# A change to a kernel

A Trainium2 kernel in raw Bass. Each change is traced through the code before it is run; then its result is given, and at the end why.

## The inputs

From the reference program:

~~~python
kernel_name = 'mk_gnn_preln_d2_gnn_r32_90ce99'
~~~

The reference program's inputs, by name, type and shape:

~~~text
x: float32 [3125, 128]
src: int32 [53125]
dst: int32 [53125]
edge_attr_64: float32 [53125, 64]
edge_weight: float32 [53125]
L0_gnn_W_lin: float32 [128, 128]
L0_gnn_b_lin: float32 [128]
L0_gnn_W_edge: float32 [64, 128]
L0_gnn_b_edge: float32 [128]
L1_gnn_W1: float32 [128, 128]
L1_gnn_b1: float32 [128]
L1_gnn_W2: float32 [128, 128]
L1_gnn_b2: float32 [128]
~~~

## The kernel

This version passes the check below. Parts that the changes do not touch are left out, as marked.

~~~python
from contextlib import ExitStack
import concourse.bass as bass
from concourse import mybir
F32 = mybir.dt.float32
BF16 = mybir.dt.bfloat16
I32 = mybir.dt.int32
ALU = mybir.AluOpType
ACT = mybir.ActivationFunctionType
P = 128
BANK = 512
def build_graph_layers(nc, x, src, dst, edge_attr, edge_weight, W_lin, b_lin, W_edge, b_edge,
                       W1, b1, W2, b2, out):
    N, D = x.shape
    E, DE = edge_attr.shape
    T = -(-N // P)
    NP = T * P
    NR = N - (T - 1) * P
    OFF = NP - N
    C = -(-E // P)
    ER = E - (C - 1) * P
    K = 4
    PL = C // K
    LROW = K * P
    LR = E - (PL - 1) * LROW
    DX = DE + 2
    NB = -(-NP // BANK)
    EPS = 1e-5
    assert C % K == 0 and PL <= P and D == P and DX <= P
    TC = T + 1
    MX = 5
    REC = DE + 4
    ROW = DE + MX
    LEAD = (PL - 1) // 16 * 16
    NREC = 4
    STG = 4
    NSTG = 4
    UNIT = STG * NSTG
    UNITS = C // UNIT
    assert C % UNIT == 0 and T % NREC == 1
    table = nc.dram_tensor("node_table", [NP, D], F32, kind="Internal").ap()
    records = nc.dram_tensor("records", [T * P * TC, REC], F32, kind="Internal").ap()
    wmat = nc.dram_tensor("wmat", [NP, N], F32, kind="Internal").ap()
    with ExitStack() as ctx:
        def sb(name, shape, dt=F32):
            return ctx.enter_context(nc.sbuf_tensor(name, shape, dt))
        def sem(name):
            return ctx.enter_context(nc.semaphore(name))
        def psum(name, shape, dt=F32):
            return ctx.enter_context(nc.psum_tensor(name, shape, dt))
# ... lines 50 to 65 left out
        rec = sb("rec", [P, NREC, TC, REC])
# ... lines 67 to 85 left out
        zeros = sb("zeros", [P, BANK])
# ... lines 87 to 95 left out
        dhiB = sb("dhiB", [P, C], BF16)
        cumB = sb("cumB", [T, C], BF16)
        before = sb("before", [P, C])
        bad = sb("bad", [P, 4])
# ... lines 100 to 102 left out
        far = sb("far", [P, 1])
# ... lines 104 to 140 left out
        list_pads = sem("list_pads")
        zeros_set = sem("zeros_set")
        first_meta = sem("first_meta")
        pads_set = sem("pads_set")
        pos_ready = sem("pos_ready")
        meta_kept = sem("meta_kept")
        lists_taken = sem("lists_taken")
        edge_w_t = sem("edge_w_t")
        first_part = sem("first_part")
        rest_ready = sem("rest_ready")
        second_part = sem("second_part")
        ln_shift = sem("ln_shift")
        ident_set = sem("ident_set")
        pool_consts = sem("pool_consts")
        consts = sem("consts")
        spread_set = sem("spread_set")
        zeros_first = sem("zeros_first")
        zeros_rest = sem("zeros_rest")
        bias_sum = sem("bias_sum")
        lists_f = sem("lists_f")
        lists_t = sem("lists_t")
        hi_ready = sem("hi_ready")
        oh_src_ready = sem("oh_src_ready")
        oh_dst_ready = sem("oh_dst_ready")
        tot_done = sem("tot_done")
        cum_ready = sem("cum_ready")
        rank_done = sem("rank_done")
        rank_taken = sem("rank_taken")
        pairs_done = sem("pairs_done")
        pairs_copied = sem("pairs_copied")
        count_done = sem("count_done")
# ... lines 172 to 187 left out
        chunk_done = sem("chunk_done")
        stage_in = [sem(f"stage_in{k}") for k in range(NSTG)]
        scattered = [sem(f"scattered{k}") for k in range(NSTG)]
        rec_in = [sem(f"rec_in{k}") for k in range(NREC)]
        ohd_ready = sem("ohd_ready")
# ... lines 193 to 220 left out
        coef_ready = sem("coef_ready")
        deg_safe = sem("deg_safe")
        deg_sqrt = sem("deg_sqrt")
        out_done = sem("out_done")
        dve_chain = sem("dve_chain")
        fast_chain = sem("fast_chain")
        general_chain = sem("general_chain")
        pool_turn = sem("pool_turn")
        HALF = C // 2
        FIRST = 3
        EARLY = (FIRST + 1) * UNIT
        PARTS = ((0, EARLY), (EARLY, C))
        ZFIRST = 6
        G = 5
        PAIRS = [(c, min(C, c + 20 * G)) for c in range(0, C - 20, 20 * G)]
        PAIRS[-1] = (PAIRS[-1][0], C)
        PIECE = 5
        WEIGHED = range(2, TC, 3)
        BY_ACT = TC - len(WEIGHED)
        STORES = 4
        EDGE_ADDS = (4, 8, 12, 16, 20)
        FROM = 3
        ADD = 1
        PIECES = 6 * 2 * 3
        assert NB == 7 and T - 1 == 4 * (NB - 1)
        def pieces_at(j):
            twos = PIECES - (TC - FROM)
            first = max(0, j - FROM) + min(max(0, j - FROM), twos)
            return list(range(first, first + (1 if j - FROM >= twos else 2))) if j >= FROM else []
        def nodes_of(j):
            return NR if j == 0 else P
        def upper_half(ap):
            return ap.bitcast(BF16).rearrange("p (n h) -> p n h", h=2)[:, :, 1]
        banks = [(b * BANK, min(NP, (b + 1) * BANK)) for b in range(NB)]
        def columns_of(t):
            lo, hi = max(0, t * P - OFF), (t + 1) * P - OFF
            cut = min(hi, (lo // BANK + 1) * BANK)
            return [(a, b) for a, b in ((lo, cut), (cut, hi)) if a < b]
        block = ctx.enter_context(nc.Block())
        def group(g):
            return range(4 * g, min(T, 4 * g + 4))
        def weight_tiles(eng, body):
            body(0, 0)
            with eng.Fori(0, (T - 5) // 4) as q:
                for c in range(1, 5):
                    body(q, c)
            for c in range((T - 5) // 4 * 4 + 1, T):
                body(0, c)
        def slot_of(r, c):
            return (c + r * T) % 4
        def sorted_fits(eng):
            eng.wait_ge(flag_ready, 1)
            return eng.value_load(flagI[0:1, 0:1], min_val=0, max_val=1)
        def build_tiles(eng, body):
            for m in range(NREC):
                body(0, m)
            with eng.Fori(1, T // NREC) as q:
                for m in range(NREC):
                    body(q, m)
            body(T // NREC, 0)
        def zero_tile(eng, t, done):
            at = records[t * P * TC:(t + 1) * P * TC, :].rearrange("(p j) r -> p (j r)", p=P)
            eng.dma_start(at.rearrange("p (a r) -> p a r", a=4),
                          zeros[:, 0:TC * REC // 4].unsqueeze(1).broadcast_to([P, 4, TC * REC // 4])).then_inc(done, 16)
        @block.sync
        def _(sp):
            full = (PL - 1) * LROW
            def load_rows(to, a, done):
                sp.dma_start(to[0:LEAD, 0:LROW], a[0:LEAD * LROW].rearrange("(p n) -> p n", n=LROW)).then_inc(done, 16)
                sp.dma_start(to[LEAD:PL - 1, 0:LROW],
                             a[LEAD * LROW:full].rearrange("(p n) -> p n", n=LROW)).then_inc(done, 16)
                sp.dma_start(to[PL - 1:PL, 0:LR], a[full:E].rearrange("(p n) -> p n", p=1)).then_inc(done, 16)
            sp.wait_ge(list_pads, 3)
            load_rows(listI[:, 0, :], src, lists_in)
            load_rows(listI[:, 1, :], dst, lists_in)
            load_rows(listF[:, 2, :], edge_weight, edge_w_in)
# ... lines 297 to 299 left out
            def stage_edges(unit, k):
                row = unit * (UNIT * P) + k * (STG * P)
                sp.dma_start(stage[:, k, :, 0:DE],
                             edge_attr[bass.ds(row, STG * P), :].rearrange("(c p) f -> p c f", p=P)).then_inc(stage_in[k], 16)
            def stage_meta(unit, k):
                sp.dma_start(stage[:, k, :, DE:ROW],
                             metaX[:, bass.ds(unit * UNIT + k * STG, STG), :]).then_inc(stage_in[k], 16)
            for k in range(NSTG):
                stage_edges(0, k)
            sp.wait_ge(pos_ready, 1)
            zeroed = ZFIRST
            for n in range(FIRST):
                for k in range(NSTG):
                    sp.wait_ge(scattered[k], (n + 1) * 16 * STG)
                    stage_edges(n + 1, k)
                    stage_meta(n + 1, k)
                    for t in range(zeroed, min(T, zeroed + 2)):
                        zero_tile(sp, t, zeros_rest)
                    zeroed = min(T, zeroed + 2)
            sp.wait_ge(pos_ready, 2)
            fast = sorted_fits(sp)
            with sp.If(fast):
                def stage_load(unit, k, last=False):
                    if last:
                        at = (C - STG) * P
                        sp.dma_start(stage[:, k, 0:STG - 1, 0:DE],
                                     edge_attr[at:(C - 1) * P, :].rearrange("(c p) f -> p c f", p=P)).then_inc(stage_in[k], 16)
                        sp.dma_start(stage[0:ER, k, STG - 1, 0:DE], edge_attr[(C - 1) * P:E, :]).then_inc(stage_in[k], 16)
                    else:
                        stage_edges(unit, k)
                    stage_meta(unit, k)
                def refill(n, ks):
                    for k in ks:
                        sp.wait_ge(scattered[k], n * (16 * STG) + 16 * STG)
                        stage_load(n + 1, k)
                def next_units(first, end):
                    with sp.If(first < end):
                        with sp.Fori(first, end) as n:
                            refill(n, range(NSTG))
                def unit(t):
                    return sp.value_load(unitI[0:1, bass.ds(t, 1)], min_val=0, max_val=UNITS - 2)
                def load_records(t, m):
                    sp.wait_ge(rec_free, t + 1)
                    at = records[bass.ds(t * (P * TC), P * TC), :].rearrange("(p j) r -> p j r", p=P)
                    sp.dma_start(rec[:, m, :, :], at).then_inc(rec_in[m], 16)
                def tile_records(t, m):
                    first, end = unit(t), unit(t + 1)
                    with sp.If(first < end):
                        next_units(first, end - 1)
                        held = sp.value_load(heldI[0:1, bass.ds(t, 1)], min_val=1, max_val=NSTG)
                        for k in range(NSTG):
                            refill(end - 1, [k])
                            with sp.If(held == k + 1):
                                load_records(t, m)
                    with sp.Else():
                        load_records(t, m)
                with sp.Fori(0, (T - 3) // NREC) as q:
                    for m in range(NREC):
                        tile_records(q * NREC + m, m)
                for t in range((T - 3) // NREC * NREC, T - 3):
                    tile_records(t, t % NREC)
                next_units(unit(T - 3), UNITS - 2)
                ends = [sp.value_load(tailI[0:1, q:q + 1], min_val=1, max_val=2 * NSTG) for q in range(2)]
                for n in range(2 * NSTG):
                    k = n % NSTG
                    sp.wait_ge(scattered[k], (UNITS - 1 + n // NSTG) * 16 * STG)
                    if n < NSTG:
                        stage_load(UNITS - 1, k, last=(k == NSTG - 1))
                    for q, end in enumerate(ends):
                        with sp.If(end == n + 1):
                            load_records(T - 3 + q, (T - 3 + q) % NREC)
                load_records(T - 1, (T - 1) % NREC)
                sp.wait_ge(row_ready, T)
                for n in range(STORES):
                    cols = slice(n * N // STORES, (n + 1) * N // STORES)
                    sp.dma_start(wmat[(T - 1) * P:NP, cols], rows[:, 0, 1, cols]).then_inc(w_out[0], 16)
                sp.wait_ge(sum_done, 1)
                sp.wait_ge(w_out[0], 16 * STORES * (T // 2 + 1))
                for r in range(2):
                    def load_weights(q, c):
                        k = slot_of(r, c)
                        sp.wait_ge(w_used, q * 4 + (c + 1 + r * T))
                        sp.dma_start(wslot[:, k, 0:N], wmat[bass.ds(q * (4 * P) + c * P, P), :]).then_inc(w_in[k], 16)
                    weight_tiles(sp, load_weights)
            with sp.Else():
                sp.wait_ge(zeros_first, 16 * ZFIRST)
                sp.wait_ge(zeros_rest, 16 * (T - ZFIRST))
                for k in range(NSTG):
                    sp.wait_ge(stage_in[k], 32 * FIRST + 16)
                sp.wait_ge(gen_consts, 2)
                with sp.Fori(0, HALF - 1) as i:
                    for k in range(2):
                        sp.wait_ge(chunk_done, 2 * i + k + 1)
                        sp.dma_start(erow[:, k, 0:DE], edge_attr[bass.ds(i * (2 * P) + k * P, P), :]).then_inc(erow_in[k], 16)
                sp.wait_ge(chunk_done, C - 1)
                sp.dma_start(erow[:, 0, 0:DE], edge_attr[(C - 2) * P:(C - 1) * P, :]).then_inc(erow_in[0], 16)
                sp.wait_ge(chunk_done, C)
                sp.dma_start(erow[0:ER, 1, 0:DE], edge_attr[(C - 1) * P:E, :]).then_inc(erow_in[1], 16)
                for r in range(3):
# ... lines 399 to 403 left out
            for g in range(NB):
                sp.wait_ge(rows_done, 2 * NB + g + 1)
                lo, hi = max(1, group(g)[0]), group(g)[-1] + 1
                sp.dma_start(out[lo * P - OFF:hi * P - OFF, :].rearrange("(t p) f -> p t f", p=P), z_sb[:, lo:hi, :]).then_inc(out_done, 16)
                if g == 0:
                    sp.dma_start(out[0:NR, :], z_sb[OFF:P, 0, :]).then_inc(out_done, 16)
            sp.wait_ge(out_done, 16 * (NB + 1))
        @block.gpsimd
        def _(pool):
            tail = LEAD // 32 * 32
            pool.memset(listI[tail:P, 0, LR:LROW + 1], -1 - OFF).then_inc(list_pads, 1)
            pool.memset(listI[tail:P, 1, LR:LROW + 1], N - 1).then_inc(list_pads, 1)
            pool.memset(listF[tail:P, 2, LR:LROW], 0.0).then_inc(list_pads, 1)
            pool.wait_ge(list_pads, 3)
            pool.iota(iotaF[:, :], [[1, P]], base=0, channel_multiplier=0,
                      allow_small_or_imprecise_dtypes=True).then_inc(pool_consts, 1)
            pool.iota(pcol[:, :], [[0, 1]], base=0, channel_multiplier=1,
                      allow_small_or_imprecise_dtypes=True).then_inc(pool_consts, 1)
            pool.memset(zeros[:, :], 0.0).then_inc(zeros_set, 1)
            pool.memset(x_sb[:, 0, :], 0.0).then_inc(pads_set, 1)
            pool.memset(we[:, :], 0.0).then_inc(pads_set, 1)
            pool.memset(ones_col[:, :], 1.0).then_inc(pool_consts, 1)
            pool.memset(metaX[:, :, 0], 1.0).then_inc(pool_consts, 1)
            def scatter(k, c, n=P):
                pool.indirect_dma_start(
                    out=records[:, :], out_offset=bass.IndirectOffsetOnAxis(
                        ap=stage[0:n, k, c, REC:ROW].bitcast(I32), axis=0),
                    in_=stage[0:n, k, c, 0:REC], in_offset=None).then_inc(scattered[k], 16)
            pool.wait_ge(zeros_first, 16 * ZFIRST)
            pool.wait_ge(first_meta, 1)
            for n in range(FIRST):
                for k in range(NSTG):
                    pool.wait_ge(stage_in[k], n * 32 + 16)
                    for c in range(STG):
                        scatter(k, c)
            fast = sorted_fits(pool)
            with pool.If(fast):
                pool.wait_ge(zeros_rest, 16 * (T - ZFIRST))
                with pool.Fori(FIRST, UNITS - 1) as n:
                    for k in range(NSTG):
                        pool.wait_ge(stage_in[k], n * 32 + 16)
                        pool.sem_inc(pool_turn, 1)
                        for c in range(STG):
                            scatter(k, c)
                for k in range(NSTG):
                    pool.wait_ge(stage_in[k], UNITS * 32 - 16 + (16 if k == NSTG - 1 else 0))
                    for c in range(STG):
                        scatter(k, c, ER if k == NSTG - 1 and c == STG - 1 else P)
            with pool.Else():
                pool.iota(iota_n, [[1, NP]], base=OFF, channel_multiplier=0,
                          allow_small_or_imprecise_dtypes=True).then_inc(gen_consts, 1)
                pool.memset(erow[:, :, :], 1.0).then_inc(gen_consts, 1)
                for r in range(3):
                    pool.wait_ge(table_out, 16 * (r + 1))
                    with pool.Fori(0, HALF) as i:
                        for k in range(2):
                            pool.wait_ge(idx_ready, 2 * i + k + 1 + r * C)
                            pool.wait_ge(msg_ready, 2 * i + k + 1 + r * C)
                            pool.sem_inc(pool_turn, 1)
                            pool.indirect_dma_start(
                                out=gath[:, k, :], out_offset=None, in_=table[:, :],
                                in_offset=bass.IndirectOffsetOnAxis(ap=slotI[:, k, :], axis=0)).then_inc(gath_in[k], 16)
        @block.scalar
        def _(act):
            act.wait_ge(ident_set, 1)
            act.activation(spread[:, :, :], ident[0:T, 0:T].unsqueeze(2).broadcast_to([T, T, P]), ACT.Copy).then_inc(spread_set, 1)
            act.wait_ge(zeros_set, 1)
            for t in range(ZFIRST):
                zero_tile(act, t, zeros_first)
            act.dma_start(x_sb[:, 1:T, :], x[NR:N, :].rearrange("(t p) f -> p t f", p=P)).then_inc(x_in, 16)
            act.wait_ge(pads_set, 2)
            act.dma_start(x_sb[OFF:P, 0, :], x[0:NR, :]).then_inc(x_in, 16)
            act.dma_start(wl[:, :], W_lin).then_inc(weights_in, 16)
            act.dma_start(w1[:, :], W1).then_inc(weights_in, 16)
            act.dma_start(w2[:, :], W2).then_inc(weights_in, 16)
            act.dma_start(we[0:DE, :], W_edge).then_inc(weights_in, 16)
            act.dma_start(we[DE:DE + 1, :], b_lin.rearrange("(a d) -> a d", a=1)).then_inc(weights_in, 16)
            act.dma_start(be[DE:DE + 1, :], b_edge.rearrange("(a d) -> a d", a=1)).then_inc(weights_in, 16)
            act.dma_start(b1s[:, :], b1.rearrange("(a d) -> a d", a=1).broadcast_to([P, D])).then_inc(weights_in, 16)
            act.dma_start(b2s[:, :], b2.rearrange("(a d) -> a d", a=1).broadcast_to([P, D])).then_inc(weights_in, 16)
            def keep_list(f):
                act.activation(metaP[:, f, :].rearrange("p (l k) -> p l k", k=K),
                               acc[:, (4 + f) * BANK:(4 + f) * BANK + K * PL].rearrange("p (k l) -> p l k", k=K), ACT.Copy)
# ... lines 487 to 499 left out
            def copy_sums(r, dstT, n):
                for b, (lo, hi) in enumerate(banks):
                    act.wait_ge(sum_done, r * NB + b + 1)
                    hi = min(hi, N)
                    act.activation(dstT[0:n, OFF + lo:OFF + hi], acc[0:n, lo:hi], ACT.Copy).then_inc(sum_copied, 1)
            fast = sorted_fits(act)
            with act.If(fast):
                act.sem_inc(rec_free, NREC)
                def weigh(q, u):
                    s, j = u % 4, u % TC
                    if j in WEIGHED:
                        return
                    act.wait_ge(ohd_ready, q * (NREC * TC) + u + 1)
                    act.activation(ohw[:, s, :], ohs[:, s, :], ACT.Copy,
                                   scale=rec[:, (u // TC) % NREC, j, DE + 1:DE + 2]).then_inc(ohw_ready, 1)
                AHEAD = 2
                def take_last(t):
                    act.wait_ge(last_added, t)
                    act.activation(last_row[:, :], work[0][:, 3 * P:3 * P + NR], ACT.Copy).then_inc(last_taken, 1)
                def store_row(q, m, n):
                    if n == 0:
                        act.wait_ge(row_ready, q * NREC + (m + 1))
                    cols = slice(n * N // STORES, (n + 1) * N // STORES)
                    act.dma_start(wmat[bass.ds(q * (NREC * P) + m * P, P), cols],
                                  rows[:, m % 2, 1, cols]).then_inc(w_out[m % 2], 16)
# ... lines 525 to 558 left out
                for q in range(PIECE):
                    at = slice(q * NP // PIECE, (q + 1) * NP // PIECE)
                    act.wait_ge(rest_ready, q + 1)
                    act.activation(parts[1][:, at], rows_z[:, at], ACT.Copy).then_inc(second_part, 1)
# ... lines 563 to 565 left out
                def copy_bank(g):
                    act.wait_ge(bank_done, g + 1)
                    act.activation(sum0[:, OFF + g * BANK:OFF + (g + 1) * BANK], acc[:, g * BANK:(g + 1) * BANK],
                                   ACT.Copy).then_inc(bank_copied, 1)
                def copy_edges(g):
                    lo, hi = banks[g]
                    act.wait_ge(edge_t, g + 1)
                    act.activation(edgeT[0:DX, lo:hi], work[(g + 1) % 2][0:DX, 0:hi - lo], ACT.Copy).then_inc(edge_copied, 1)
# ... lines 574 to 578 left out
                act.wait_ge(row_summed, T + 2)
                take_last(T)
                act.wait_ge(deg_safe, 1)
                act.activation(degpos[:, :], deg[:, :], ACT.Sqrt).then_inc(deg_sqrt, 1)
                for g in range(1, NB):
                    copy_edges(g)
                act.sem_inc(sum_copied, 2 * NB)
            with act.Else():
                copy_sums(0, edgeT, DX)
                copy_sums(1, sumT, P)
                act.wait_ge(deg_safe, 1)
                act.activation(degpos[:, :], deg[:, :], ACT.Sqrt).then_inc(deg_sqrt, 1)
            for g in range(NB):
                at = slice(group(g)[0], group(g)[-1] + 1)
                act.wait_ge(ln_var, g + 2)
                act.activation(std[:, at], std[:, at], ACT.Sqrt).then_inc(ln_std, 1)
            for r in range(2):
                with act.If(fast):
                    def scale_rows(q, c):
                        k, t = slot_of(r, c), q * 4 + c
                        act.wait_ge(w_used, t + (1 + r * T))
                        if r == 0:
                            act.wait_ge(coef_ready, q + (c // 4 + 1))
                            act.activation(hslot[:, k, :], row_of(x_sb, t), ACT.Relu, bias=coef[:, 1, bass.ds(t, 1)],
                                           scale=coef[:, 0, bass.ds(t, 1)]).then_inc(h_ready, 1)
                        else:
                            act.wait_ge(rows_done, q + (NB + c // 4 + 1))
                            act.activation(hslot[:, k, :], row_of(z_sb, t), ACT.Relu,
                                           scale=dinv[:, bass.ds(t, 1)]).then_inc(h_ready, 1)
                    def row_of(a, t):
                        return a[:, bass.ds(t, 1), :].rearrange("p a f -> p (a f)")
                    weight_tiles(act, scale_rows)
                copy_sums(2 + r, sumT, P)
        @block.tensor
        def _(pe):
            def turn_list(f):
                for k in range(K):
                    mm = pe.transpose(acc[:, (4 + f) * BANK + k * PL:(4 + f) * BANK + (k + 1) * PL],
                                      listF[0:PL, f, k * P:(k + 1) * P], ident[0:PL, 0:PL])
                return mm
# ... lines 619 to 658 left out
            pe.wait_ge(bad_ready, 1)
            pe.matmul(acc[0:1, 6 * BANK + 64:6 * BANK + 65], bad[:, 2:3], ones_col[:, :], start=True, stop=True).then_inc(bad_done, 1)
            def clear_sums(n, bs):
                for lo, hi in bs:
                    pe.matmul(acc[0:n, lo:hi], zeros[:, 0:n], zeros[:, 0:hi - lo], start=True, stop=False,
                              skip_group_check=True)
# ... lines 665 to 693 left out
            def project(r, g, sums=sumT):
                for t in group(g):
                    cols = slice(t * P, (t + 1) * P)
                    mm = pe.matmul(acc[:, cols], sums[:, cols], (wl, w1, w2)[r][:, :], start=True, stop=(r > 0))
                    if r == 0:
                        mm = pe.matmul(acc[:, cols], edgeT[0:DX, cols], we[0:DX, :], start=False, stop=True)
                mm.then_inc(proj_done, 1)
            pe.wait_ge(zeros_set, 1)
            fast = sorted_fits(pe)
            with pe.If(fast):
# ... lines 704 to 706 left out
                def sum_row(t, par, n):
                    if n == 0:
                        pe.wait_ge(row_ready, t + 1)
                    lo = n // 3 * (BANK // 2)
                    hi = lo + BANK // 2
                    return pe.matmul(acc[:, lo:hi], parts[n % 3][:, bass.ds(t * P, P)], upper_half(rows[:, par, 0, lo:hi]),
                                     start=False, stop=False, skip_group_check=True)
                def sum_row_last(t, par):
                    for q in range(3):
                        mm = pe.matmul(work[0][:, 3 * P:3 * P + NR], parts[q][:, bass.ds(t * P, P)],
                                       upper_half(rows[:, par, 0, 6 * BANK:N]), start=(q == 0), stop=(q == 2),
                                       skip_group_check=True)
                    return mm
# ... lines 720 to 749 left out
                def tile(q, m):
                    for j in range(TC):
                        chunk(q, m, j)
                build_tiles(pe, tile)
                def turn_edges(g):
                    if g >= 2:
                        pe.wait_ge(edge_copied, g - 1)
                    for t in group(g):
                        mm = pe.transpose(work[(g + 1) % 2][0:DX, (t % 4) * P:(t % 4 + 1) * P], edge_acc[:, t, :], ident[:, :])
                    mm.then_inc(edge_t, 1)
# ... lines 760 to 773 left out
                for g in range(NB):
                    if 0 < g < NB - 1:
                        turn_edges(g + 1)
                    pe.wait_ge(bank_copied, min(g + 1, NB - 1))
                    pe.wait_ge(edge_copied, g + 1)
                    project(0, g, sum0)
# ... lines 780 to 825 left out
        def _(dve):
            def chained(done):
                count = [0]
                def link(ins):
                    count[0] += 1
                    ins.then_inc(done, 1)
                    dve.wait_ge(done, count[0])
                return link
            link, link_fast, link_general = chained(dve_chain), chained(fast_chain), chained(general_chain)
            def wide(col):
                return col.unsqueeze(2).broadcast_to([P, T, D])
            def variances():
                dve.tensor_scalar(std[:, :], mv[:, :, 1], EPS, None, ALU.add).then_inc(ln_var, 1)
# ... lines 839 to 849 left out
            for f in range(2):
                dve.tensor_scalar(listF[0:PL, f, :], listI[0:PL, f, 0:LROW], float(OFF), None, ALU.add).then_inc(lists_f, 1)
            S_HI, D_HI, WR, POS, S_LO, D_LO = range(6)
            earlier = [before, tf[:, S_LO, :]]
            def listed(f, lo, hi):
                return acc[:, (4 + f) * BANK:(4 + f) * BANK + K * PL].rearrange("p (k l) -> p l k", k=K)[:, lo // K:hi // K, :]
            def by_list(a):
                return a.rearrange("p (l k) -> p l k", k=K)
            def record_rows(q, lo, hi):
# ... lines 859 to 866 left out
                for j in range(T):
                    dve.tensor_scalar(oh_src[:, j, at], shiB[:, at], float(j), None, ALU.is_equal).then_inc(oh_src_ready, 1)
                dve.tensor_copy(tf[:, S_HI, at], ti[:, 2, at])
                link(dve.tensor_copy(by_list(ti[:, 1, at]), listed(1, lo, hi)))
# ... lines 871 to 896 left out
                link(dve.tensor_copy(by_list(metaX[:, at, 1]), listed(2, lo, hi)))
                dve.sem_inc(lists_taken, 1)
                for j in range(T):
                    dve.wait_ge(rank_done, q * T + j + 1)
                    if j >= 2:
                        dve.wait_ge(rank_taken, q * T + j - 1)
                    dve.copy_predicated(earlier[j % 2][:, at], oh_src[:, j, at].bitcast(mybir.dt.uint16),
                                        acc[:, (j % 4) * BANK:(j % 4) * BANK + hi - lo]).then_inc(rank_taken, 1)
                dve.wait_ge(rank_taken, (q + 1) * T)
# ... lines 906 to 910 left out
                link(dve.tensor_copy(tf[:, POS, at], listI[:, 1, at]))
                link(dve.scalar_tensor_tensor(out=tf[:, S_HI, at], in0=tf[:, WR, at], scalar=float(TC),
                                              in1=tf[:, S_HI, at], op0=ALU.mult, op1=ALU.add))
                link(dve.tensor_tensor(tf[:, POS, at], tf[:, POS, at], tf[:, D_LO, at], ALU.mult))
                link(dve.tensor_tensor(tf[:, POS, at], tf[:, POS, at], tf[:, S_HI, at], ALU.add))
                if q == 0:
                    dve.tensor_copy(stage_rows[:, :, REC].bitcast(I32), tf[:, POS, 0:UNIT])
                    dve.tensor_copy(stage_rows[:, :, DE:REC], metaX[:, 0:UNIT, 0:MX - 1]).then_inc(first_meta, 1)
                dve.tensor_copy(metaX[:, at, 4].bitcast(I32), tf[:, POS, at]).then_inc(pos_ready, 1)
            for q, (lo, hi) in enumerate(PARTS):
                record_rows(q, lo, hi)
            for lo, hi in PAIRS:
                dve.tensor_tensor(dst_by_chunk[:, lo:hi, :], dhiB[:, lo:hi].unsqueeze(2).broadcast_to([P, hi - lo, T]),
                                  iotaB[:, :].unsqueeze(1).broadcast_to([P, hi - lo, T]), ALU.is_equal).then_inc(oh_dst_ready, 1)
            link(dve.memset(bad[:, :], 0.0))
            link(dve.tensor_tensor(listF[0:PL, 0, 0:LROW - 1], listF[0:PL, 1, 0:LROW - 1], listF[0:PL, 1, 1:LROW], ALU.is_gt))
            link(dve.tensor_reduce(bad[0:PL, 0:1], listF[0:PL, 0, 0:LROW - 1], mybir.AxisListType.X, ALU.add))
            link(dve.tensor_reduce(far[:, :], dhiB[:, 0:FIRST * UNIT], mybir.AxisListType.X, ALU.max))
            link(dve.scalar_tensor_tensor(out=bad[:, 0:1], in0=far[:, :], scalar=float(ZFIRST), in1=bad[:, 0:1],
                                          op0=ALU.is_ge, op1=ALU.add))
            dve.wait_ge(next_in, 16)
            link(dve.tensor_scalar(listF[0:PL - 1, 0, 0:1], listI[0:PL - 1, 1, LROW:LROW + 1], float(OFF), None, ALU.add))
            link(dve.tensor_tensor(bad[0:PL - 1, 3:4], listF[0:PL - 1, 1, LROW - 1:LROW], listF[0:PL - 1, 0, 0:1], ALU.is_gt))
            dve.wait_ge(x_in, 32)
            for t in range(T):
                last = dve.bn_stats(stats[:, t, :], x_sb[:, t, :])
            link(last)
            for t in range(T):
                last = dve.bn_aggr(mv[:, t, :], stats[:, t, :])
            link(last)
            variances()
            dve.wait_ge(ln_std, 1)
            link(dve.reciprocal(rstd[:, :], std[:, :]))
# ... lines 944 to 947 left out
            dve.wait_ge(count_done, 1)
            dve.tensor_reduce(rowsum[:, :], acc[0:T, 4 * BANK:4 * BANK + T], mybir.AxisListType.X, ALU.add).then_inc(rowsum_ready, 1)
            link(dve.scalar_tensor_tensor(out=cnt[0:T, 0:T], in0=ident[0:T, 0:T], scalar=-float(P),
                                          in1=acc[0:T, 4 * BANK:4 * BANK + T], op0=ALU.mult, op1=ALU.add))
            link(dve.tensor_reduce(bad[0:T, 1:2], cnt[0:T, 0:T], mybir.AxisListType.X, ALU.max))
            link(dve.tensor_scalar(bad[0:T, 1:2], bad[0:T, 1:2], -float(P), 0.0, ALU.add, ALU.max))
            link(dve.tensor_tensor(bad[:, 2:3], bad[:, 0:1], bad[:, 1:2], ALU.add))
            dve.wait_ge(cum_done, 1)
            ends = acc[0:1, 6 * BANK:6 * BANK + T]
            link(dve.memset(unitI[:, :], FIRST))
            dve.tensor_scalar(unitF[:, :], ends, float(UNIT * P - 1), float((FIRST + 1) * UNIT * P - 1), ALU.add, ALU.max)
            link(dve.tensor_scalar(bufF[:, :], ends, float(STG * P - 1), None, ALU.add))
            dve.tensor_copy(unitI[:, 1:T + 1], unitF[:, :])
            link(dve.tensor_copy(bufI[:, :], bufF[:, :]))
            dve.tensor_scalar(unitI[:, 1:T + 1], unitI[:, 1:T + 1], (UNIT * P).bit_length() - 1, None, ALU.arith_shift_right)
            link(dve.tensor_scalar(bufI[:, :], bufI[:, :], (STG * P).bit_length() - 1, None, ALU.arith_shift_right))
            dve.tensor_scalar(tailI[:, :], bufI[:, T - 3:T - 1], -(UNITS - 2) * NSTG, 1, ALU.add, ALU.max)
            link(dve.scalar_tensor_tensor(out=heldI[:, :], in0=unitI[:, 1:T + 1], scalar=-float(NSTG), in1=bufI[:, :],
# ... lines 966 to 968 left out
            link(dve.tensor_tensor(bad[0:1, 2:3], bad[0:1, 2:3], unitF[:, 0:1], ALU.add))
            dve.tensor_tensor(bad[:, 2:3], bad[:, 2:3], bad[:, 3:4], ALU.add).then_inc(bad_ready, 1)
            dve.wait_ge(bad_done, 1)
            dve.tensor_scalar(flagI[:, :], acc[0:1, 6 * BANK + 64:6 * BANK + 65], 0.0, None, ALU.is_equal).then_inc(flag_ready, 1)
            dve.wait_ge(weights_in, 16 * 8)
            dve.tensor_tensor(we[DE:DE + 1, :], we[DE:DE + 1, :], be[DE:DE + 1, :], ALU.add).then_inc(bias_sum, 1)
            def take_slots(n, i, k):
                dve.tensor_copy(slotF[:, k, :], metaP[:, :, bass.ds(2 * i + k, 1)].rearrange("p f a -> p (f a)")).then_inc(ew_ready, 1)
            def one_hot(k):
                dve.tensor_scalar(onehot[:, k, :], iota_n, slotF[:, k, 0:1], None, ALU.is_equal).then_inc(oh_ready, 1)
            def weigh_rows(r):
                with dve.Fori(0, HALF) as i:
                    for k in range(2):
                        n = 2 * i + k + 1
                        dve.wait_ge(chunk_done, n + (r + 1) * C)
                        take_slots(n, i, k)
                        dve.tensor_copy(slotI[:, k, :], metaP[:, 1, bass.ds(2 * i + k, 1)]).then_inc(idx_ready, 1)
                        dve.wait_ge(ew_ready, n + (r + 1) * C)
                        one_hot(k)
                        dve.wait_ge(gath_in[k], i * 16 + 16 + r * HALF * 16)
                        dve.tensor_scalar(msg[:, k, :], gath[:, k, :], ones_col[:, :] if r == 0 else slotF[:, k, 2:3],
                                          None, ALU.mult).then_inc(msg_ready, 1)
            fast = sorted_fits(dve)
            with dve.If(fast):
# ... lines 993 to 1009 left out
                def one_hots(q, u):
                    m, j, s = (u // TC) % NREC, u % TC, u % 4
                    r = rec[:, m, j, :]
                    if j == 0:
                        dve.wait_ge(rec_in[m], q * 16 + (16 + 16 * (u // (NREC * TC))))
                    dve.wait_ge(built, q * (NREC * TC) + (u + 1))
                    dve.tensor_scalar(ohd[:, s, :], iotaD[:, :], r[:, DE + 3:DE + 4], None, ALU.is_equal)
                    ins = dve.tensor_scalar(ohs[:, s, :], iotaF[:, :], r[:, DE + 2:DE + 3], None, ALU.is_equal)
                    if j in WEIGHED:
                        ins = dve.tensor_scalar(ohw[:, s, :], iotaF[:, :], r[:, DE + 2:DE + 3], r[:, DE + 1:DE + 2],
                                                ALU.is_equal, ALU.mult)
                    ins.then_inc(ohd_ready, 1)
                AHEAD = 3
# ... lines 1023 to 1035 left out
                def add_second(t, par):
                    dve.wait_ge(evac, t * TC + TC)
                    n = P if not isinstance(t, int) or t else NR
                    at = rows[:, par, :, bass.ds(t * P - OFF, P)] if n == P else rows[:, par, :, 0:NR]
                    dve.tensor_tensor(at, at, second[:, par, 0:2 * P].rearrange("p (m n) -> p m n", m=2)[:, :, P - n:P],
                                      ALU.add).then_inc(row_ready, 1)
                    at = edge_acc[:, bass.ds(t, 1), :].rearrange("p a f -> p (a f)")
                    dve.wait_ge(edge_added, t + 2)
                    dve.tensor_tensor(at, at, second[:, par, 2 * P:2 * P + DX], ALU.add).then_inc(second_added, 1)
                def add_edges(t, par, q):
                    part = slice(q * T // len(EDGE_ADDS), (q + 1) * T // len(EDGE_ADDS))
                    if q == 0:
                        dve.wait_ge(second_added, t + 1)
                    ins = dve.tensor_tensor(edge_acc[:, part, :], edge_acc[:, part, :], edge_row[:, par, part, :], ALU.add)
                    if q == len(EDGE_ADDS) - 1:
                        ins.then_inc(edge_added, 1)
                def add_last(t):
                    dve.wait_ge(last_taken, t + 1)
                    dve.tensor_tensor(sum0[:, OFF + 6 * BANK:NP], sum0[:, OFF + 6 * BANK:NP], last_row[:, :],
                                      ALU.add).then_inc(last_added, 1)
# ... lines 1056 to 1063 left out
                link_fast(dve.tensor_scalar(dinv[:, :], deg[:, :], 0.0, None, ALU.is_gt))
                dve.tensor_scalar(deg[:, :], deg[:, :], 1e-30, None, ALU.max).then_inc(deg_safe, 1)
                add_last(T - 1)
            with dve.Else():
# ... lines 1068 to 1082 left out
                link_general(dve.tensor_scalar(dinv[:, :], deg[:, :], 0.0, None, ALU.is_gt))
                dve.tensor_scalar(deg[:, :], deg[:, :], 1e-30, None, ALU.max).then_inc(deg_safe, 1)
            link(dve.memset(sumT[:, 0:OFF], 0.0))
            dve.wait_ge(deg_sqrt, 1)
            link(dve.reciprocal(degpos[:, :], degpos[:, :]))
            link(dve.tensor_tensor(dinv[:, :], dinv[:, :], degpos[:, :], ALU.mult))
            def proj(g):
                lo, hi = banks[g]
                return acc[:, lo:hi].rearrange("p (t f) -> p t f", f=D)
            def of(a, g):
                return a[:, group(g)[0]:group(g)[-1] + 1, :]
            def stats_of(g):
                dve.wait_ge(rows_done, g + 1)
                for t in group(g):
                    last = dve.bn_stats(stats[:, t, :], x_sb[:, t, :])
                last.then_inc(stats_taken, 1)
            def variances_of(g):
                dve.wait_ge(stats_taken, g + 1)
                for t in group(g):
                    last = dve.bn_aggr(mv[:, t, :], stats[:, t, :])
                last.then_inc(aggr_taken, 1)
                at = slice(group(g)[0], group(g)[-1] + 1)
                dve.wait_ge(aggr_taken, g + 1)
                dve.tensor_scalar(std[:, at], mv[:, at, 1], EPS, None, ALU.add).then_inc(ln_var, 1)
            def coefs_of(g):
                at = slice(group(g)[0], group(g)[-1] + 1)
                dve.wait_ge(ln_std, g + 2)
                dve.reciprocal(rstd[:, at], std[:, at]).then_inc(rstd_ready, 1)
                dve.wait_ge(rstd_ready, g + 1)
                dve.tensor_tensor(coef[:, 0, at], rstd[:, at], dinv[:, at], ALU.mult).then_inc(gain_ready, 1)
                dve.wait_ge(gain_ready, g + 1)
                dve.scalar_tensor_tensor(out=coef[:, 1, at], in0=mv[:, at, 0], scalar=-1.0, in1=coef[:, 0, at],
                                         op0=ALU.mult, op1=ALU.mult).then_inc(coef_ready, 1)
            for g in range(NB + 3):
                if g < NB:
                    dve.wait_ge(proj_done, g + 1)
                    dve.scalar_tensor_tensor(out=of(x_sb, g), in0=proj(g), scalar=0.0, in1=of(x_sb, g),
                                             op0=ALU.max, op1=ALU.add).then_inc(rows_done, 1)
                if 1 <= g <= NB:
                    stats_of(g - 1)
                if 2 <= g <= NB + 1:
                    variances_of(g - 2)
                if g >= 3:
                    coefs_of(g - 3)
            with dve.If(1 - fast):
                dve.wait_ge(coef_ready, NB)
                link_general(dve.tensor_tensor(z_sb[:, :, :], x_sb[:, :, :], wide(coef[:, 0, :]), ALU.mult))
                link_general(dve.tensor_tensor(z_sb[:, :, :], z_sb[:, :, :], wide(coef[:, 1, :]), ALU.add))
                dve.tensor_scalar(z_sb[:, :, :], z_sb[:, :, :], 0.0, None, ALU.max).then_inc(z_ready, 1)
                weigh_rows(1)
            def scale_back(r, g):
                dve.wait_ge(proj_done, r * NB + g + 1)
                for t in group(g):
                    last = dve.scalar_tensor_tensor(out=z_sb[:, t, :], in0=acc[:, t * P:(t + 1) * P], scalar=dinv[:, t:t + 1],
                                                    in1=b1s[:, :] if r == 1 else x_sb[:, t, :], op0=ALU.mult, op1=ALU.add)
                last.then_inc(rows_done, 1)
            for g in range(NB):
                scale_back(1, g)
            with dve.If(1 - fast):
                dve.wait_ge(rows_done, 2 * NB)
                link_general(dve.tensor_scalar(z_sb[:, :, :], z_sb[:, :, :], 0.0, None, ALU.max))
                dve.tensor_tensor(z_sb[:, :, :], z_sb[:, :, :], wide(dinv[:, :]), ALU.mult).then_inc(z_ready, 1)
                weigh_rows(2)
            link(dve.tensor_tensor(x_sb[:, :, :], x_sb[:, :, :], b2s[:, :].unsqueeze(1).broadcast_to([P, T, D]), ALU.add))
            for g in range(NB):
                scale_back(2, g)
_INS = ['x', 'src', 'dst', 'edge_attr_64', 'edge_weight', 'L0_gnn_W_lin', 'L0_gnn_b_lin', 'L0_gnn_W_edge',
        'L0_gnn_b_edge', 'L1_gnn_W1', 'L1_gnn_b1', 'L1_gnn_W2', 'L1_gnn_b2']
def kernel(**inputs):
    import numpy as _np
    import concourse.bacc as _bacc
    from concourse import mybir as _mybir
    from concourse.bass_utils import run_bass_kernel_spmd as _run
    nc = _bacc.Bacc("TRN2", target_bir_lowering=False, num_devices=1)
    arrays, args = {}, []
    for name in _INS:
        a = _np.ascontiguousarray(inputs[name])
        arrays[f"in_{name}_dram"] = a
        args.append(nc.dram_tensor(f"in_{name}_dram", a.shape, _mybir.dt.from_np(a.dtype), kind="ExternalInput").ap())
    out = nc.dram_tensor("out_dram", inputs["x"].shape, _mybir.dt.float32, kind="ExternalOutput").ap()
# ... lines 1163 to 1166 left out
~~~

## The check

Each version is built for the chip and then run in the instruction-level simulator with its race detector on. The run must end, and the outputs must be finite and agree with the reference within bounds. A version can fail by a data race, a semaphore race, a deadlock, NaN or inf, wrong values, a read of memory that it has not written, or a refusal by the build. The simulator fills memory that was never written with NaN and refuses most reads of bytes that still belong to an earlier tile. The race detector takes semaphore waits and drains, with what follows from them, as order. Queue order serves between TensorE's matmuls and transposes, except in the row-tile case below; on another engine it does not order a compute instruction's write after an earlier compute instruction's read, whatever the distance. It also counts as data races, when nothing orders them, two engines on one PSUM bank and 32-partition quadrant, reads included; two matmuls from different row tiles of one tiling mode into one bank and quadrant; and two Pool instructions in which different Q7 cores both read or both write the same 16 partitions, the cores being counted from each operand's start partition. A wait on an engine's compute instruction covers its earlier compute instructions. Most reads of SBUF or PSUM bytes last written under another tensor's name are refused, padding included.

## Change 1, to the kernel above

~~~diff
--- before.py
+++ after.py
@@ -155,7 +155,9 @@
         consts = sem("consts")
         spread_set = sem("spread_set")
         zeros_first = sem("zeros_first")
+        zeros_mid = sem("zeros_mid")
         zeros_rest = sem("zeros_rest")
+        rec_zero = sem("rec_zero")
         bias_sum = sem("bias_sum")
         lists_f = sem("lists_f")
         lists_t = sem("lists_t")
@@ -230,10 +232,9 @@
         FIRST = 3
         EARLY = (FIRST + 1) * UNIT
         PARTS = ((0, EARLY), (EARLY, C))
-        ZFIRST = 6
+        ZFIRST, ZMID, MIDDLE = 6, 15, 8
         G = 5
-        PAIRS = [(c, min(C, c + 20 * G)) for c in range(0, C - 20, 20 * G)]
-        PAIRS[-1] = (PAIRS[-1][0], C)
+        PAIRS = [(c, min(C, c + 5 * G)) for c in range(0, C, 5 * G)]
         PIECE = 5
         WEIGHED = range(2, TC, 3)
         BY_ACT = TC - len(WEIGHED)
@@ -279,9 +280,12 @@
                     body(q, m)
             body(T // NREC, 0)
         def zero_tile(eng, t, done):
-            at = records[t * P * TC:(t + 1) * P * TC, :].rearrange("(p j) r -> p (j r)", p=P)
-            eng.dma_start(at.rearrange("p (a r) -> p a r", a=4),
-                          zeros[:, 0:TC * REC // 4].unsqueeze(1).broadcast_to([P, 4, TC * REC // 4])).then_inc(done, 16)
+            eng.dma_start(records[t * P * TC:(t + 1) * P * TC, :].rearrange("(p j) r -> p j r", p=P),
+                          rec[:, NREC - 1, :, :]).then_inc(done, 16)
+        def all_zeroed(eng):
+            eng.wait_ge(zeros_first, 16 * ZFIRST)
+            eng.wait_ge(zeros_mid, 16 * (ZMID - ZFIRST))
+            eng.wait_ge(zeros_rest, 16 * (T - ZMID))
         @block.sync
         def _(sp):
             full = (PL - 1) * LROW
@@ -314,7 +318,7 @@
                     stage_edges(n + 1, k)
                     stage_meta(n + 1, k)
                     for t in range(zeroed, min(T, zeroed + 2)):
-                        zero_tile(sp, t, zeros_rest)
+                        zero_tile(sp, t, zeros_mid if t < ZMID else zeros_rest)
                     zeroed = min(T, zeroed + 2)
             sp.wait_ge(pos_ready, 2)
             fast = sorted_fits(sp)
@@ -339,6 +343,8 @@
                 def unit(t):
                     return sp.value_load(unitI[0:1, bass.ds(t, 1)], min_val=0, max_val=UNITS - 2)
                 def load_records(t, m):
+                    if m == NREC - 1:
+                        all_zeroed(sp)
                     sp.wait_ge(rec_free, t + 1)
                     at = records[bass.ds(t * (P * TC), P * TC), :].rearrange("(p j) r -> p j r", p=P)
                     sp.dma_start(rec[:, m, :, :], at).then_inc(rec_in[m], 16)
@@ -382,8 +388,7 @@
                         sp.dma_start(wslot[:, k, 0:N], wmat[bass.ds(q * (4 * P) + c * P, P), :]).then_inc(w_in[k], 16)
                     weight_tiles(sp, load_weights)
             with sp.Else():
-                sp.wait_ge(zeros_first, 16 * ZFIRST)
-                sp.wait_ge(zeros_rest, 16 * (T - ZFIRST))
+                all_zeroed(sp)
                 for k in range(NSTG):
                     sp.wait_ge(stage_in[k], 32 * FIRST + 16)
                 sp.wait_ge(gen_consts, 2)
@@ -419,6 +424,7 @@
                       allow_small_or_imprecise_dtypes=True).then_inc(pool_consts, 1)
             pool.iota(pcol[:, :], [[0, 1]], base=0, channel_multiplier=1,
                       allow_small_or_imprecise_dtypes=True).then_inc(pool_consts, 1)
+            pool.memset(rec[:, NREC - 1, :, :], 0.0).then_inc(rec_zero, 1)
             pool.memset(zeros[:, :], 0.0).then_inc(zeros_set, 1)
             pool.memset(x_sb[:, 0, :], 0.0).then_inc(pads_set, 1)
             pool.memset(we[:, :], 0.0).then_inc(pads_set, 1)
@@ -438,13 +444,17 @@
                         scatter(k, c)
             fast = sorted_fits(pool)
             with pool.If(fast):
-                pool.wait_ge(zeros_rest, 16 * (T - ZFIRST))
-                with pool.Fori(FIRST, UNITS - 1) as n:
-                    for k in range(NSTG):
-                        pool.wait_ge(stage_in[k], n * 32 + 16)
-                        pool.sem_inc(pool_turn, 1)
-                        for c in range(STG):
-                            scatter(k, c)
+                def scatter_units(lo, hi):
+                    with pool.Fori(lo, hi) as n:
+                        for k in range(NSTG):
+                            pool.wait_ge(stage_in[k], n * 32 + 16)
+                            pool.sem_inc(pool_turn, 1)
+                            for c in range(STG):
+                                scatter(k, c)
+                pool.wait_ge(zeros_mid, 16 * (ZMID - ZFIRST))
+                scatter_units(FIRST, MIDDLE)
+                pool.wait_ge(zeros_rest, 16 * (T - ZMID))
+                scatter_units(MIDDLE, UNITS - 1)
                 for k in range(NSTG):
                     pool.wait_ge(stage_in[k], UNITS * 32 - 16 + (16 if k == NSTG - 1 else 0))
                     for c in range(STG):
@@ -467,7 +477,7 @@
         def _(act):
             act.wait_ge(ident_set, 1)
             act.activation(spread[:, :, :], ident[0:T, 0:T].unsqueeze(2).broadcast_to([T, T, P]), ACT.Copy).then_inc(spread_set, 1)
-            act.wait_ge(zeros_set, 1)
+            act.wait_ge(rec_zero, 1)
             for t in range(ZFIRST):
                 zero_tile(act, t, zeros_first)
             act.dma_start(x_sb[:, 1:T, :], x[NR:N, :].rearrange("(t p) f -> p t f", p=P)).then_inc(x_in, 16)
@@ -588,14 +598,24 @@
                 copy_sums(1, sumT, P)
                 act.wait_ge(deg_safe, 1)
                 act.activation(degpos[:, :], deg[:, :], ACT.Sqrt).then_inc(deg_sqrt, 1)
-            for g in range(NB):
-                at = slice(group(g)[0], group(g)[-1] + 1)
+            def root(g, n=4):
+                at = bass.ds(g * 4, n)
                 act.wait_ge(ln_var, g + 2)
                 act.activation(std[:, at], std[:, at], ACT.Sqrt).then_inc(ln_std, 1)
+            root(0)
+            with act.If(1 - fast):
+                with act.Fori(1, NB - 1) as g:
+                    root(g)
+                root(NB - 1, 1)
             for r in range(2):
                 with act.If(fast):
                     def scale_rows(q, c):
                         k, t = slot_of(r, c), q * 4 + c
+                        if r == 0 and c % 4 == 1:
+                            if isinstance(q, int):
+                                root(NB - 1, 1)
+                            else:
+                                root(q + 1)
                         act.wait_ge(w_used, t + (1 + r * T))
                         if r == 0:
                             act.wait_ge(coef_ready, q + (c // 4 + 1))
@@ -928,6 +948,9 @@
             link(dve.tensor_reduce(far[:, :], dhiB[:, 0:FIRST * UNIT], mybir.AxisListType.X, ALU.max))
             link(dve.scalar_tensor_tensor(out=bad[:, 0:1], in0=far[:, :], scalar=float(ZFIRST), in1=bad[:, 0:1],
                                           op0=ALU.is_ge, op1=ALU.add))
+            link(dve.tensor_reduce(far[:, :], dhiB[:, 0:MIDDLE * UNIT], mybir.AxisListType.X, ALU.max))
+            link(dve.scalar_tensor_tensor(out=bad[:, 0:1], in0=far[:, :], scalar=float(ZMID), in1=bad[:, 0:1],
+                                          op0=ALU.is_ge, op1=ALU.add))
             dve.wait_ge(next_in, 16)
             link(dve.tensor_scalar(listF[0:PL - 1, 0, 0:1], listI[0:PL - 1, 1, LROW:LROW + 1], float(OFF), None, ALU.add))
             link(dve.tensor_tensor(bad[0:PL - 1, 3:4], listF[0:PL - 1, 1, LROW - 1:LROW], listF[0:PL - 1, 0, 0:1], ALU.is_gt))
@@ -1113,7 +1136,7 @@
                 dve.wait_ge(gain_ready, g + 1)
                 dve.scalar_tensor_tensor(out=coef[:, 1, at], in0=mv[:, at, 0], scalar=-1.0, in1=coef[:, 0, at],
                                          op0=ALU.mult, op1=ALU.mult).then_inc(coef_ready, 1)
-            for g in range(NB + 3):
+            for g in range(NB + 2):
                 if g < NB:
                     dve.wait_ge(proj_done, g + 1)
                     dve.scalar_tensor_tensor(out=of(x_sb, g), in0=proj(g), scalar=0.0, in1=of(x_sb, g),
@@ -1122,8 +1145,10 @@
                     stats_of(g - 1)
                 if 2 <= g <= NB + 1:
                     variances_of(g - 2)
-                if g >= 3:
+                if 3 <= g <= 4:
                     coefs_of(g - 3)
+            for g in range(2, NB):
+                coefs_of(g)
             with dve.If(1 - fast):
                 dve.wait_ge(coef_ready, NB)
                 link_general(dve.tensor_tensor(z_sb[:, :, :], x_sb[:, :, :], wide(coef[:, 0, :]), ALU.mult))
~~~

### Trace

1. Hunks in order.
 - New semaphores `zeros_mid`, `rec_zero`.
 - `ZFIRST, ZMID, MIDDLE = 6, 15, 8`. `PAIRS` now cuts at 25 chunks instead of 100, so `oh_dst_ready` gets more increments.
 - `zero_tile` reads `rec[:, NREC - 1]` instead of `zeros`. `all_zeroed` is new.
 - SP splits its zero DMAs over `zeros_mid` and `zeros_rest`. `load_records` calls `all_zeroed` for slot 3. The general branch uses `all_zeroed`.
 - Pool memsets rec slot 3 and splits the scatter loop at unit 8.
 - ACT waits on `rec_zero`. The square roots move into `root`, mostly inside `scale_rows`.
 - DVE adds a second range test into `bad` and postpones `coefs_of(2..6)` past the round-0 loop.

2. Sizes. `NB == 7` and `T - 1 == 4 * (NB - 1)` give T=25, TC=26, NREC=4. The source `rec[:, 3, :, :]` is [128, 26, REC]. The destination `"(p j) r -> p j r"` is [128, 26, REC]. Both are F32 and neither is PSUM, so the DMA is legal. No new SBUF tensor appears, so no space sum is needed.

3. Who writes rec slot 3 before the first zero DMA? `pool.memset(rec[:, NREC - 1, :, :], 0.0).then_inc(rec_zero, 1)`, and ACT has `act.wait_ge(rec_zero, 1)`. SP never waits on `rec_zero`. Its first `zero_tile(sp, 6, ...)` follows `sp.wait_ge(scattered[0], 64)`. Those scatters follow `pool.wait_ge(zeros_first, 16 * ZFIRST)`, and those DMAs were issued by ACT after `rec_zero`. The chain orders SP's reads after the memset.

4. Does ACT need `zeros_set` elsewhere? Its printed code no longer reads `zeros`. PE keeps `pe.wait_ge(zeros_set, 1)`. The x_sb pad has its own `pads_set` wait. Closed.

5. Counts of the zero DMAs. `zeroed` starts at 6 and SP has 3*4=12 trips: 6,7; 8,9; ...; trip 5 takes 14 (mid) and 15 (rest); trip 10 takes 24; trips 11 and 12 are empty. Mid gets tiles 6..14 = 9, so 144 = 16*(15-6). Rest gets 15..24 = 10, so 160 = 16*(25-15). Every wait on these is for the full total, so no partial DMA count is trusted.

6. Can a record load overwrite the zero source while a zero DMA still reads it? Slot 3 is first loaded at t=3, m=3, after `all_zeroed(sp)` asks 96, 144, 160. Tail loads use slots 22%4=2, 23%4=3, 24%4=0, and the slot 3 one waits again on totals already met. All DMAs were issued before `sorted_fits(sp)`, so no cycle arises.

7. Can a record load see an unfinished zero of its own tile? Tiles 0, 1, 2 belong to `zeros_first`, covered by step 3. Tile 3 and all later ones follow SP's `all_zeroed` at tile 3. Closed.

8. Can scatters cross zero DMAs? Units 0..2 need only zeros_first, guarded by the old test. Units 3..7 run after `zeros_mid` 144, so tiles 0..14 are zero. The new guard takes the maximum of `dhiB[:, 0:MIDDLE * UNIT]`, 128 columns = units 0..7, and adds 1 to `bad` where it is >= 15. `bad` nonzero makes `flagI` 0 and the general branch runs. Units 8 and later follow `zeros_rest` 160. The split loops (3,8) and (8,UNITS-1) visit the same n with the same `stage_in[k]` waits, n*32+16.

9. Does the added DVE pair race on `far` or `bad`? Both new operations and the earlier pair are wrapped in `link`, a wait after each. The `dhiB` columns above 64 come from the second part of `record_rows` (partly left out). The pair one-hots read them before several linked waits, and those waits cover earlier DVE instructions. Closed for the printed lines.

10. `PAIRS`. Intervals are disjoint and cover 0..C, each 25 wide except perhaps the last, a multiple of G=5. The old `PAIRS[-1]` patch is not needed. The consumer of `oh_dst_ready` on PE is left out. If it follows PAIRS, the counts agree; no printed line contradicts that.

11. Are all roots issued in the fast branch? `weight_tiles`: body(0,0) has c%4=0, so no root. Fori q=0..4 with c=1 calls root(1)..root(5). c=21 with integer q=0 calls `root(6, 1)`, std column 24. c=22,23,24 call none. With root(0) before, all seven run once. The furthest slice is ds(24,1), ending at 25 <= 25. In the general branch Fori(1,6) plus root(6,1) gives the same seven.

12. Is there a cycle between ACT and DVE? DVE at g=3 runs `coefs_of(0)`, needing ln_std 2 from root(0), which needs ln_var 2 from `variances_of(0)` at g=2. Fine. At g=4 `coefs_of(1)` needs ln_std 3 from root(1). ACT reaches it after tile 0, which needs coef_ready 1 (met at g=3) and w_used 1. root(1) stands ahead of tile 1's `act.wait_ge(w_used, ...)`.

13. Does w_used 1 depend on DVE finishing rows of groups 5 and 6? Its increments are left out. The SP wait `q * 4 + (c + 1 + r * T)` over four slots suggests four starting credits; the source of those credits cannot be read here. Had they waited for all seven rows_done, DVE at g=4 would stall; nothing printed shows that.

14. Later trips. Tile 4 asks w_used 5 and coef_ready 2. Tile 0's matmuls may need all round-0 banks read, rows_done 7, reached within DVE's loop since only coefs_of(0) and (1) stand there. Then root(2) at tile 5 waits ln_var 4, already given by the loop, and lets `coefs_of(2)` go; tile 8 needs coef_ready 3. Last: root(6) at tile 21 needs ln_var 8, and tile 24 needs coef_ready 7. Each root precedes its first consumer by three tiles.

15. Does DVE miss anything? `range(NB + 2)` is g=0..8; `variances_of` runs at 2..8 for 0..6. Coefs 0,1 are in the loop and 2..6 after, in order, so the `rstd_ready` and `gain_ready` counts g+1 hold. Later rounds start after this on DVE. The general `dve.wait_ge(coef_ready, NB)` is met, since its roots do not wait on tiles.

16. Sqrt and Relu now alternate on ACT. The Trainium skill's ScalarE page says the back end puts a table load before activations needing one, so this costs time at most. The ACT write of std columns and DVE's reciprocal are ordered by `ln_var` and `ln_std`.

17. Weighing. The riskiest new access is the reuse of rec slot 3 as zero source and load target, closed by `all_zeroed(sp)` before the m=3 load. The remaining doubt is the unseen PE consumer of `PAIRS` and the unseen w_used credits. No printed line leads to a failure, so the forecast is that the version passes.

Verdict before the run: it passes the check (chance of passing: 80 in 100).

### Result

The version passed the check.

## Why change 1 passed

A near version deadlocked:

~~~text
DeadlockException: Deadlock detected!
simulate(): machine quiescent with 21 timeline(s) still parked — deadlock:
  core 0 I-4213: parked on SemWait { wait: SyncWait { sync_type: semaphore, id: 189, ant_name: Some("w_used"), wait_mode: sem_ge_reg, wait_value: None, wait_reg: Some("Activation_tmp_4209") }, receive_overhead_ns: 4 }
  core 0 I-7035: parked on SemWait { wait: SyncWait { sync_type: semaphore, id: 200, ant_name: Some("rows_done"), wait_mode: sem_ge_imm, wait_value: Some(7), wait_reg: None }, receive_overhead_ns: 29 }
[cut]
~~~

From that version to this one:

~~~diff
--- before.py
+++ after.py
@@ -1137,5 +1137,5 @@
                 dve.scalar_tensor_tensor(out=coef[:, 1, at], in0=mv[:, at, 0], scalar=-1.0, in1=coef[:, 0, at],
                                          op0=ALU.mult, op1=ALU.mult).then_inc(coef_ready, 1)
-            for g in range(NB + 3):
+            for g in range(NB + 2):
                 if g < NB:
                     dve.wait_ge(proj_done, g + 1)
@@ -1146,6 +1146,8 @@
                 if 2 <= g <= NB + 1:
                     variances_of(g - 2)
-                if g >= 3:
+                if 3 <= g <= 4:
                     coefs_of(g - 3)
+            for g in range(2, NB):
+                coefs_of(g)
             with dve.If(1 - fast):
                 dve.wait_ge(coef_ready, NB)
~~~

The easiest place to break is the ring between ACT, DVE and the engine that waits on `rows_done`. In the fast branch root(2) is issued only at tile 5, behind ACT's `w_used` wait of 5 at tile 4. DVE's `coefs_of(2)` needs `ln_std` 4, which root(2) gives.

The near version ran `coefs_of(g - 3)` for every g from 3. At g=5 DVE has raised `rows_done` to 6 and then stops in `coefs_of(2)`, so the seventh increment, due at g=6, never comes. The message shows that state: I-7035 parked on `rows_done` 7 (likely PE) and I-4213, with an Activation register, parked on `w_used` (likely tile 4, value 5). DVE's own park is cut from the message.

Here `if 3 <= g <= 4` keeps only `coefs_of(0)` and `coefs_of(1)` in the loop. Their roots are issued before the `w_used` wait of tile 0 and of tile 1. All seven `rows_done` increments and `ln_var` up to 8 then come without root(2), and `for g in range(2, NB)` runs the rest. The semaphore rule comes from the code. Reuse of rec slot 3 is held by `all_zeroed(sp)` before its first load.

On a chip. No chip run of this version is shown, and a pass in the simulator leaves that open.

The trace in hindsight. The forecast was right. Step 14 decided it: `rows_done` 7 must be reached with only `coefs_of(0)` and `coefs_of(1)` in the loop. It said "may need"; the near version's message confirms a wait on 7.

One slip, in step 14: "Each root precedes its first consumer by three tiles" fails for root(0), which stands directly before tile 0; root(1) to root(6), at tiles 1, 5, ..., 21, do precede tiles 4, 8, ..., 24 by three.

Steps 10 and 13 rested on left-out lines: the consumer of `oh_dst_ready` and the first `w_used` credits. The passing run settles both for the simulator, as it does the left-out part of `record_rows` behind step 9. The general branch of the new schedule is not shown as run.

To carry over. When an activation is moved behind a per-tile wait in its own engine's loop, follow its consumer: every increment by the consumer's engine that this tile wait needs must be issued before the consumer blocks, here `rows_done` 7 before `coefs_of(2)`.
